# A change to a kernel

A Trainium2 kernel in raw Bass. Each change is traced through the code before it is run; then its result is given, and at the end why.

## The inputs

From the reference program:

~~~python
kernel_name = 'mk_lm_tower_d1_tok_ids768_r4_fb9ed2'
~~~

The reference program's inputs, by name, type and shape:

~~~text
x: int32 [32, 128]
mask_BS_i1_0: int32 [32, 128]
fside_BSS_graph: float32 [32, 128, 128]
L0_tok_tok_emb: float32 [30522, 192]
L0_tok_seg_emb: float32 [2, 192]
L0_tok_pos_emb: float32 [128, 192]
L0_tok_dense_w: float32 [192, 192]
L0_tok_dense_b: float32 [192]
L0_tok_ln_gamma: float32 [192]
L0_tok_ln_beta: float32 [192]
L0_attn_Wq: float32 [192, 768]
L0_attn_bq: float32 [768]
L0_attn_Wk: float32 [192, 768]
L0_attn_bk: float32 [768]
L0_attn_Wv: float32 [192, 768]
L0_attn_bv: float32 [768]
L0_attn_Wo: float32 [768, 192]
L0_attn_bo: float32 [192]
L0_ffn_Wr: float32 [8, 192]
L0_ffn_Wi: float32 [8, 768, 192]
L0_ffn_bi: float32 [8, 768]
L0_ffn_Wo: float32 [8, 192, 768]
L0_ffn_bo: float32 [8, 192]
~~~

## The kernel

This version passes the check below. Parts that the changes do not touch are left out, as marked.

~~~python
import concourse.bass as bass
from concourse import mybir
from contextlib import ExitStack
f32 = mybir.dt.float32
f32r = mybir.dt.float32r
bf16 = mybir.dt.bfloat16
i32 = mybir.dt.int32
u32 = mybir.dt.uint32
ALU = mybir.AluOpType
ACT = mybir.ActivationFunctionType
AX = mybir.AxisListType
P = 128
B, S, D = 32, 128, 192
DC = D // 2
NH, HD = 12, 64
A = NH * HD
HALF = 32
BAND = 2 * HALF + 1
G = 4
NG = B // G
SLOT = HALF + S
PITCH = NH * SLOT
HEAD_PAIRS = ((0, 4), (4, 6))
NE, F = 8, 768
FC = F // P
T = B * S
REGION = T + P
ROW = D + 2
NOWHERE = NE * REGION
TILES = (2 * T + NE * (P - 1)) // P
NO_TOKEN = 2 * T
CONSTANTS = 23
KC = 5
def wait_apart(eng, passed, sem, value):
    if not isinstance(value, int):
        value = eng.to_reg(value)
        eng.wait_ge(passed, 1)
    if not isinstance(value, int) or value > 0:
        eng.wait_ge(sem, value)
def exists(m):
    return not isinstance(m, int) or 0 <= m < B
def wait_count(eng, sem, value):
    if not isinstance(value, int) or value > 0:
        eng.wait_ge(sem, value)
def attention_block(nc, dram, route):
    x_ids, mask, graphT = dram["ids"], dram["mask"], dram["graphT"]
    out, shear, rows = dram["out"], dram["shear"], dram["rows"]
    ctx = ExitStack()
    with ctx:
        def sb(name, shape, dt=f32):
            return ctx.enter_context(nc.sbuf_tensor(name, shape, dt))
        def sem(name):
# ... lines 53 to 66 stand in the diff
        ident = sb("ident", [P, P])
        before = sb("before", [P, P], bf16)
        ones_bf = sb("ones_bf", [P, P], bf16)
        expert_i = sb("expert_i", [P, NE], i32)
        token_i = sb("token_i", [P, B], i32)
        expert_no = sb("expert_no", [P, NE])
        token_no = sb("token_no", [P, B])
        minus_half = sb("minus_half", [P, 1])
        ids = sb("ids", [P, B + G], i32)
        seg_i = sb("seg_i", [P, B + G], i32)
        seg_f = sb("seg_f", [P, B + G])
        ids4 = sb("ids4", [P, G], i32)
# ... lines 79 to 89 stand in the diff
        h_ve = sb("h_ve", [P, 1])
        h_rstd = sb("h_rstd", [P, 1])
        hn = sb("hn", [P, D])
# ... lines 93 to 100 left out
        h_res = sb("h_res", [P, B, D])
        xT = sb("xT", [P, 4, G * S], f32r)
        qT = sb("qT", [P, A // P, G * S])
        kT = sb("kT", [P, A // P, G * S])
        v = sb("v", [P, G, A])
        score = [sb(f"score{k}", [P, NH, S]) for k in range(2)]
        prob = [sb(f"prob{k}", [P, NH, S]) for k in range(2)]
# ... lines 108 to 114 left out
        probT = sb("probT", [P, NH, S])
        oT = sb("oT", [P, A // P, S])
# ... lines 117 to 140 left out
        ps_probT = [ctx.enter_context(nc.psum_tensor(f"ps_probT{i}", [P, 512], f32)) for i in range(2)]
        ps_o = ctx.enter_context(nc.psum_tensor("ps_o", [P, 1024], f32))
        ps_a = ctx.enter_context(nc.psum_tensor("ps_a", [P, 512], f32))
        ps_x = ctx.enter_context(nc.psum_tensor("ps_x", [P, 512], f32))
        ps_score = ps_s[:].rearrange("p (o i s) -> p o i s", o=2, s=S)
        ps_qk = [ps_s[:, 0:512], ps_s[:, 512:1024]]
        ps_oT = ps_o[:, 0:A].rearrange("p (c s) -> p c s", s=S)
        ps_attn = ps_o[:, A:A + D]
        ps_logits = ps_x[:, 0:NE]
        ps_rank = ps_x[:, 16:16 + NE]
        ps_total = ps_x[:, 32:32 + NE]
        ps_agg = ps_a[0:DC, 0:2 * S].rearrange("p (c s) -> p c s", s=S)
# ... lines 153 to 158 stand in the diff
        pad_zero = sem("pad_zero")
        setup_pool = sem("setup_pool")
        setup_dve = sem("setup_dve")
        w_hi = sem("w_hi")
        w_lo = sem("w_lo")
# ... lines 164 to 169 stand in the diff
        proj_mm = sem("proj_mm")
        h0_done = sem("h0_done")
        h0_rstd = sem("h0_rstd")
        hn_done = sem("hn_done")
        h1_done = sem("h1_done")
# ... lines 175 to 205 left out
        x2T_ev = sem("x2T_ev")
        logit_mm = sem("logit_mm")
        choice = sem("choice")
# ... lines 209 to 214 left out
        rowa_free = [sem(f"rowa_free{k}") for k in range(2)]
        rowb_free = [sem(f"rowb_free{k}") for k in range(2)]
        block = ctx.enter_context(nc.Block())
        def bcast(row):
            return bass.AP(row.tensor, row.offset, [[0, P]] + list(row.ap))
        def all_heads(stat, w=BAND):
            return stat[:].unsqueeze(2).broadcast_to([P, NH, w])
        @block.sync
# ... lines 223 to 237 stand in the diff
            sp.dma_start(w_router[:], dram["router"].rearrange("(c p) e -> p c e", p=DC)).then_inc(const_in, 16)
            sp.dma_start(w_o[:], dram["wo"].rearrange("(c p) e -> p c e", p=P)).then_inc(const_in, 16)
            sp.wait_ge(setup_pool, 1)
# ... lines 241 to 245 left out
            def store_h2(m, k):
                wait_apart(sp, setup_pool, h2_done, 3 * m + 1)
                sp.dma_start(out[bass.ds(m * S, S), :], h2[k % 2][:]).then_inc(out_free[k % 2], 16)
            def shift(c, k):
                wait_apart(sp, setup_pool, score_ev, 2 * c + 2)
                sp.dma_start(shear[0:P * PITCH].rearrange("(n h m) -> n h m", h=NH, m=SLOT)[:, :, HALF:SLOT],
                             score[k % 2][:]).then_inc(shear_out, 16)
                wait_apart(sp, setup_pool, shear_out, 16 * c + 16)
                wait_apart(sp, setup_pool, probT_mm, 3 * c - 3)
                sp.dma_start(prob[k % 2][:, :, 0:BAND],
                             bass.AP(shear.tensor, 0, [[PITCH + 1, P], [SLOT, NH], [1, BAND]])).then_inc(band_in, 16)
            def group(g):
                n = 4 * g
                if exists(n + 4):
                    for k in range(G):
                        wait_apart(sp, setup_pool, agg_mm, n + k + 1)
                        load_graph(n + 4 + k, k)
                for k in range(G):
# ... lines 264 to 266 left out
                    if exists(c - 1):
                        wait_apart(sp, setup_pool, band_in, 16 * c)
# ... lines 269 to 278 left out
        def _(pool):
            setup = [0]
            def made(ins):
                setup[0] += 1
                ins.then_inc(setup_pool, 1)
                pool.wait_ge(setup_pool, setup[0])
            made(pool.memset(prob[0][:], 0.0))
            made(pool.memset(ids[:, B:B + G], 0))
            pool.wait_ge(ids_in, 32)
            pool.tensor_copy(ids4[:], ids[:, 0:G]).then_inc(staged, 1)
            pool.wait_ge(staged, 1)
            def gather(k):
                pool.indirect_dma_start(tok[k][:], None, dram["tok_emb"],
# ... lines 292 to 294 left out
            made(pool.memset(seg_i[:, B:B + G], 0))
            made(pool.tensor_copy(seg_f[:], seg_i[:]))
            pool.tensor_copy(seg4[:], seg_f[:, 0:G]).then_inc(staged, 1)
            made(pool.memset(minus_half[:], -0.5))
            made(pool.memset(ident[:], 0.0))
            made(pool.affine_select(out=ident[:], in_=ident[:], compare_op=ALU.not_equal, fill=1.0, base=0,
# ... lines 301 to 307 left out
            made(pool.iota(token_i[:], pattern=[[S, B]], base=0, channel_multiplier=1))
            made(pool.tensor_copy(token_no[:], token_i[:]))
            made(pool.tensor_scalar(route[:], expert_no[:], float(REGION), None, ALU.mult))
            made(pool.memset(ones_bf[:], 1.0))
# ... lines 312 to 334 stand in the diff
                wait_apart(pool, setup_pool, done, 2 * n + 1)
                pool.tensor_tensor(out_[:], ve[:], minus_half[:], ALU.pow).then_inc(done, 1)
            def rstd0(a):
                rstd(h0_done, 3 * a + 3, h_mv, h_ve, h_rstd, 1e-12, h0_rstd, a)
            def affine(a, k):
                wait_apart(pool, setup_pool, hn_done, a + 1)
                pool.tensor_tensor(hg[:], hn[:], gamma[:], ALU.mult).then_inc(h1_done, 1)
                wait_apart(pool, setup_pool, h1_done, 2 * a + 1)
                pool.tensor_tensor(h1[k % 2][:], hg[:], beta[:], ALU.add).then_inc(h1_done, 1)
            def keep(a, k):
                wait_apart(pool, setup_pool, h1_done, 2 * a + 2)
                pool.tensor_tensor(h_res[:, bass.ds(a, 1), :].rearrange("p o d -> p (o d)"), h1[k % 2][:],
                                   attn_bo[:], ALU.add).then_inc(kept, 1)
            def rstd1_(a):
                rstd(h1_stat, 2 * a + 2, mv1, ve1, rstd1, 1e-5, h1_rstd, a)
            def low_part(a, k):
                wait_apart(pool, setup_pool, x_done, 3 * a + 3)
# ... lines 352 to 357 stand in the diff
                pool.tensor_copy(ids4[:], ids[:, bass.ds(4 * g + 8, G)]).then_inc(staged, 1)
                wait_apart(pool, setup_pool, staged, 2 * g + 5)
            def subtract_max(n, k):
                wait_apart(pool, setup_pool, max_done, 2 * n + 2)
# ... lines 362 to 365 left out
            def scatter(n, k):
                wait_apart(pool, setup_pool, placed, 9 * n + 9)
                pool.tensor_copy(row_a[k % 2][:, D + 1:D + 2], token_no[:, bass.ds(n, 1)]).then_inc(row_done, 1)
                wait_apart(pool, setup_pool, rowb_x, n + 1)
                pool.tensor_copy(row_b[k % 2][:, D + 1:D + 2], token_no[:, bass.ds(n, 1)]).then_inc(row_done, 1)
                wait_apart(pool, setup_pool, row_done, 2 * n + 2)
# ... lines 372 to 386 stand in the diff
                gather(k)
            def group(g):
                n = 4 * g
# ... lines 390 to 393 left out
                for k in range(G):
# ... lines 395 to 397 left out
                    if more and k == 0:
                        embed(a, 0)
                    if more and k:
                        low_part(a + (0, 0, 1, 3)[k], (0, 0, 1, 3)[k])
                    if more and k == 2:
                        affine(a + 2, 2)
                    if exists(c - 4):
                        scatter(c - 4, k)
                    if more and k < 2:
                        embed(a + k + 1, k + 1)
                        rstd0(a + k)
                        affine(a + k, k)
                    if more and k == 2:
                        rstd1_(a + 2)
                        rstd0(a + 3)
# ... lines 413 to 417 left out
                    if more and k == 1:
# ... lines 419 to 421 left out
                        embed(a + 3, 3)
                    if more and k == 2:
                        affine(a + 3, 3)
                        keep(a + 2, 2)
                        low_part(a + 2, 2)
                        rstd1_(a + 3)
                        keep(a + 3, 3)
# ... lines 429 to 439 left out
            for k in range(2):
                pool.wait_ge(rowa_free[k], 16 * (B // 2 + 1))
                pool.wait_ge(rowb_free[k], 16 * (B // 2 + 1))
        @block.scalar
        def _(act):
            for m, raw in (("q", qT), ("k", kT), ("v", v)):
                w, flat = dram["w" + m], raw[:].rearrange("p a b -> p (a b)")
                act.dma_start(flat[:, 0:A], w[0:P]).then_inc(w_in[m], 16)
                act.dma_start(flat[0:64, A:2 * A], w[P:D]).then_inc(w_in[m], 16)
                act.dma_start(flat[64:P, A:2 * A], w[0:64]).then_inc(w_in[m], 16)
# ... lines 450 to 460 stand in the diff
                               ACT.Copy).then_inc(xt_ev, 1)
            def high(m, raw):
                act.wait_ge(w_in[m], 16 * 6)
                act.activation(w_split[m][:, 0:3, :].rearrange("p c n -> p (c n)"),
                               raw[:].rearrange("p a b -> p (a b)")[:, 0:3 * A], ACT.Copy).then_inc(w_hi, 1)
                i = "qkv".index(m)
                for p in (64, 96):
                    act.activation(bias_hi[p:p + 1, i, :], bias_row[m][p:p + 1, :], ACT.Copy).then_inc(w_hi, 1)
            def qk(g, t):
                act.wait_ge(qk_mm[0], 6 * g + t + 1)
                j = 2 * t
                dst = (qT if j < 6 else kT)[:, j % 6, :]
                act.activation(dst, ps_qk[0], ACT.Copy).then_inc(qk_ev[0], 1)
            def v_low(n, k):
                act.wait_ge(v_mm[0], n + 1)
                act.activation(v[:, k, 0:A // 2], ps_v[0][:, 0:A // 2], ACT.Copy).then_inc(v_ev[0], 1)
            def scores(n, k, units=(0, 1)):
# ... lines 478 to 480 left out
                for u in units:
                    i0, i1 = HEAD_PAIRS[u]
                    act.wait_ge(score_mm, 2 * n + u + 1)
                    act.activation(by_bank[:, :, i0:i1, :], ps_score[:, :, 0:i1 - i0, :], ACT.Copy).then_inc(score_ev, 1)
            def exps(n, k):
# ... lines 486 to 488 left out
                act.activation(e_zero[:], band_max0[:], ACT.Exp, scale=-1.0).then_inc(exp_done, 1)
            def prob_t2(n, k):
                act.wait_ge(probT_mm, 3 * n + 3)
                act.activation(probT[:, 8:12, :], ps_probT[(3 * k + 2) % 2][:].rearrange("p (h s) -> p h s", s=S),
                               ACT.Copy).then_inc(probT2_ev, 1)
            def fill(n, k):
                act.wait_ge(norm_done, 5 * n + 4)
                act.activation(prob[k % 2][:, :, BAND:S], all_heads(p_zero, S - BAND), ACT.Copy).then_inc(fill_done, 1)
            def copy_row(n, k):
                act.wait_ge(x2_done, n + 1)
                act.wait_ge(rowb_free[k % 2], 8 * (n - k) + 16 * (k // 2) + 16)
                act.activation(row_b[k % 2][:, 0:D], row_a[k % 2][:, 0:D], ACT.Copy).then_inc(rowb_x, 1)
            def o_t(n, half):
                act.wait_ge(oT_mm, 2 * n + half + 1)
                c0, c1 = ((0, 4), (4, 6))[half]
                act.activation(oT[:, c0:c1, :], ps_oT[:, c0:c1, :], ACT.Copy).then_inc(oT_ev, 1)
            def x2_t(n):
                act.wait_ge(x2T_mm, n + 1)
                act.activation(x2T[:], ps_x2T, ACT.Copy).then_inc(x2T_ev, 1)
# ... lines 508 to 522 stand in the diff
                qk(0, t)
            def group(g):
                n = 4 * g
                a = n + 4
                more = exists(a)
# ... lines 528 to 538 stand in the diff
                        agg(a + (0, 1, 3)[k])
                    if exists(c - 2):
# ... lines 541 to 543 left out
                        x_t(a + 2, 2)
                    if exists(c - 2):
# ... lines 546 to 553 stand in the diff
                        qk(g + 1, 0)
                    if exists(c - 1):
# ... lines 556 to 568 stand in the diff
            group(NG - 1)
            group(NG)
        @block.vector
# ... lines 572 to 580 stand in the diff
                dve.bn_aggr(h_mv[:], h_stats[:]).then_inc(h0_done, 1)
            def norm0(a):
                dve.wait_ge(h0_rstd, 2 * a + 2)
                dve.tensor_scalar(hn[:], h0[:], h_mv[:, 0:1], h_rstd[:, 0:1], ALU.subtract, ALU.mult).then_inc(hn_done, 1)
            def stat1(a, k):
                dve.wait_ge(h1_done, 2 * a + 2)
                dve.bn_stats(stats1[:], h1[k % 2][:]).then_inc(h1_stat, 1)
                wait_apart(dve, setup_pool, h1_stat, 2 * a + 1)
                dve.bn_aggr(mv1[:], stats1[:]).then_inc(h1_stat, 1)
            def x_parts(a, k):
                dve.wait_ge(h1_rstd, 2 * a + 2)
                if k >= 2 or not isinstance(a, int):
                    dve.wait_ge(xt_mm, a - 1)
                cat = x_cat[k % 2][:].rearrange("p c s -> p (c s)")
                dve.tensor_scalar(cat[:, 0:D].bitcast(f32r), h1[k % 2][:], mv1[:, 0:1], rstd1[:, 0:1],
                                  ALU.subtract, ALU.mult).then_inc(x_done, 1)
                dve.tensor_scalar(cat[:, 2 * D:2 * D + 64].bitcast(f32r), h1[k % 2][:, P:D], mv1[:, 0:1], rstd1[:, 0:1],
                                  ALU.subtract, ALU.mult).then_inc(x_done, 1)
                dve.tensor_scalar(x_full[:], h1[k % 2][:], mv1[:, 0:1], rstd1[:, 0:1],
                                  ALU.subtract, ALU.mult).then_inc(x_done, 1)
            def low(m, raw):
                i = "qkv".index(m)
                flat = raw[:].rearrange("p a b -> p (a b)")
                dve.wait_ge(w_hi, 3 * i + 3)
                dve.tensor_tensor(w_split[m][:, 3, :], flat[:, 0:A], w_split[m][:, 0, :].bitcast(f32),
                                  ALU.subtract).then_inc(w_lo, 1)
                dve.tensor_tensor(w_split[m][0:64, 4, :], flat[0:64, A:2 * A], w_split[m][0:64, 1, :].bitcast(f32),
                                  ALU.subtract).then_inc(w_lo, 1)
                dve.memset(w_split[m][64:P, 4, :].bitcast(f32), 0.0).then_inc(w_lo, 1)
                dve.wait_ge(w_lo, 5 * i + 3)
                dve.tensor_copy(w_split[m][64:65, 4, :], bias_hi[64:65, i, :].bitcast(f32)).then_inc(w_lo, 1)
                dve.tensor_tensor(w_split[m][96:97, 4, :], bias_row[m][96:97, :], bias_hi[96:97, i, :].bitcast(f32),
                                  ALU.subtract).then_inc(w_lo, 1)
            def qk(g, t):
                dve.wait_ge(qk_mm[1], 6 * g + t + 1)
                j = 2 * t + 1
                dst = (qT if j < 6 else kT)[:, j % 6, :]
                dve.tensor_copy(dst, ps_qk[1]).then_inc(qk_ev[1], 1)
# ... lines 619 to 657 left out
            def choose(n):
                dve.wait_ge(logit_mm, n + 1)
                dve.tensor_copy(logits[:], ps_logits).then_inc(choice, 1)
                wait_apart(dve, setup_pool, choice, 8 * n + 1)
                dve.max(top[:], logits[:]).then_inc(choice, 1)
                wait_apart(dve, setup_pool, choice, 8 * n + 2)
                dve.max_index(top_i[:], top[:], logits[:]).then_inc(choice, 1)
                dve.wait_ge(choice, 8 * n + 3)
                dve.tensor_copy(top_f[:], top_i[:, 0:2]).then_inc(choice, 1)
                dve.wait_ge(choice, 8 * n + 4)
                dve.tensor_scalar(is_1[:], expert_no[:], top_f[:, 0:1], None, ALU.is_equal).then_inc(choice, 1)
                dve.tensor_scalar(is_2[:], expert_no[:], top_f[:, 1:2], None, ALU.is_equal).then_inc(choice, 1)
                dve.wait_ge(choice, 8 * n + 6)
                dve.tensor_tensor(is_any[:], is_1[:], is_2[:], ALU.add).then_inc(choice, 1)
                dve.tensor_tensor(gap[:], top[:, 1:2], top[:, 0:1], ALU.subtract).then_inc(choice, 1)
            def place(n, k):
                dve.wait_ge(rank_mm, n + 1)
                dve.wait_ge(rank_free, n + 1)
                dve.tensor_tensor(where[:], ps_rank, route[:], ALU.add).then_inc(placed, 1)
                dve.tensor_tensor(route[:], ps_total, route[:], ALU.add).then_inc(rank_free, 1)
                dve.wait_ge(placed, 9 * n + 1)
                dve.tensor_tensor(pick1[:], where[:], is_1[:], ALU.mult).then_inc(placed, 1)
                dve.tensor_tensor(pick2[:], where[:], is_2[:], ALU.mult).then_inc(placed, 1)
                dve.wait_ge(placed, 9 * n + 3)
                dve.tensor_reduce(pos_f[:, 0:1], pick1[:], AX.X, ALU.add).then_inc(placed, 1)
                dve.tensor_reduce(pos_f[:, 1:2], pick2[:], AX.X, ALU.add).then_inc(placed, 1)
                dve.wait_ge(placed, 9 * n + 5)
                dve.wait_ge(rowb_free[k % 2], 8 * (n - k) + 16 * (k // 2) + 16)
                dve.tensor_copy(pos[k % 2][:], pos_f[:]).then_inc(placed, 1)
                dve.wait_ge(e_gap_done, n + 1)
                dve.tensor_scalar(one_e[:], e_gap[:], 1.0, None, ALU.add).then_inc(placed, 1)
                dve.wait_ge(placed, 9 * n + 7)
                dve.reciprocal(row_a[k % 2][:, D:D + 1], one_e[:]).then_inc(placed, 1)
                dve.wait_ge(placed, 9 * n + 8)
                dve.tensor_tensor(row_b[k % 2][:, D:D + 1], row_a[k % 2][:, D:D + 1], e_gap[:], ALU.mult).then_inc(placed, 1)
# ... lines 693 to 706 stand in the diff
                n = 4 * g
                a = n + 4
                more = exists(a)
                for k in range(G):
                    c = n + k
# ... lines 712 to 730 stand in the diff
                        stat1(a + 2, 2)
# ... lines 732 to 747 stand in the diff
                        residual(a + 2, 2)
                    if more and k < 3:
                        stat1(a + first, first)
                    if more and k == 3:
                        for t in range(2, 6):
                            qk(g + 1, t)
# ... lines 754 to 756 left out
            group(NG - 1)
            group(NG)
# ... lines 759 to 784 stand in the diff
            TERMS = ((0, 0), (1, 1), (2, 2), (0, 3), (3, 4))
            def qk(g, j):
                bank, t = j % 2, j // 2
                if t == 0:
                    pe.wait_ge(xt_ev, 4 * g + 4)
                if t:
                    pe.wait_ge(qk_ev[bank], 6 * g + t)
                elif not isinstance(g, int) or g:
                    pe.wait_ge(score_ev, 8 * g)
                m = "q" if j < 6 else "k"
                for i, (cx, cw) in enumerate(TERMS):
                    mm = pe.matmul(ps_qk[bank], w_split[m][:, cw, (j % 6) * P:(j % 6 + 1) * P], xT[:, cx, :],
                                   start=i == 0, stop=i == KC - 1)
                mm.then_inc(qk_mm[bank], 1)
            def values(n, k, half):
                for i, (cx, cw) in enumerate(TERMS):
                    mm = pe.matmul(ps_v[half][:, 0:A // 2], xT[:, cx, k * S:(k + 1) * S],
                                   w_split["v"][:, cw, half * (A // 2):(half + 1) * (A // 2)],
                                   start=i == 0, stop=i == KC - 1)
                mm.then_inc(v_mm[half], 1)
            def values_low(n, k, mixed):
                pe.wait_ge(h0_done, 3 * mixed - 2)
                if exists(n - 4):
                    pe.wait_ge(x2T_ev, n - 3)
                values(n, k, 0)
            def values_high(n, k, turned):
                pe.wait_ge(xt_ev, turned)
# ... lines 812 to 814 left out
            def scores(g, k, u):
# ... lines 816 to 822 left out
                for i in range(i0, i1):
                    for o in range(2):
                        mm = pe.matmul(ps_score[:, o, i - i0, :], qT[64 * o:64 * o + 64, i, k * S:(k + 1) * S],
                                       kT[64 * o:64 * o + 64, i, k * S:(k + 1) * S], start=True, stop=True)
                mm.then_inc(score_mm, 1)
            def turn_prob(n, k, u):
# ... lines 829 to 836 left out
                for h in range(4 * u, 4 * u + 4):
                    mm = pe.transpose(ps_probT[i % 2][:, (h % 4) * S:(h % 4 + 1) * S], prob[k % 2][:, h, :], ident[:])
                mm.then_inc(probT_mm, 1)
            def weigh(n, k, u):
# ... lines 841 to 849 left out
                for h in range(4 * u, 4 * u + 4):
                    r = 64 * (h % 2)
                    mm = pe.matmul(ps_oT[r:r + 64, h // 2, :], v[:, k, h * HD:(h + 1) * HD], probT[:, h, :],
                                   start=True, stop=True)
                if u:
                    mm.then_inc(oT_mm, 1)
            def output(n):
                pe.wait_ge(oT_ev, 2 * n + 2)
                for c in range(A // P):
                    mm = pe.matmul(ps_attn, oT[:, c, :], w_o[:, c, :], start=c == 0, stop=c == A // P - 1)
                mm.then_inc(attn_mm, 1)
            def turn_x2(n, k, mixed):
                pe.wait_ge(x2_done, n + 1)
                pe.wait_ge(h0_done, 3 * mixed - 2)
                if exists(n + 3):
                    pe.wait_ge(v_ev[0], n + 4)
                for c in range(2):
                    mm = pe.transpose(ps_x2T[:, c, :], row_a[k % 2][:, c * DC:(c + 1) * DC], ident[:])
                mm.then_inc(x2T_mm, 1)
            def router(n, turned):
                pe.wait_ge(x2T_ev, n + 1)
                pe.wait_ge(xt_ev, turned)
                if exists(n + 3):
                    pe.wait_ge(v_ev[1], n + 4)
                pe.wait_ge(rank_free, n + 1)
                for c in range(2):
                    mm = pe.matmul(ps_logits, x2T[:, c, :], w_router[:, c, :], start=c == 0, stop=c == 1)
                mm.then_inc(logit_mm, 1)
            def rank(n):
# ... lines 879 to 892 stand in the diff
            pe.wait_ge(w_lo, 15)
            def group(g):
                n = 4 * g
                a = n + 4
                more = exists(a)
                for k in range(G):
# ... lines 899 to 907 stand in the diff
                    if exists(c):
                        scores(g, k, 0)
                    if exists(c - 4):
                        rank(c - 4)
                    if exists(c):
                        values_low(c, k, mixed[k])
                    if exists(c - 2):
# ... lines 915 to 951 stand in the diff
                group(g)
            group(NG - 1)
            group(NG)
def expert_block(nc, dram, route):
    out, rows = dram["out"], dram["rows"]
    ctx = ExitStack()
    with ctx:
        def sb(name, shape, dt=f32):
            return ctx.enter_context(nc.sbuf_tensor("ffn_" + name, shape, dt))
        def sem(name):
            return ctx.enter_context(nc.semaphore("ffn_" + name))
        w_in = sb("w_in", [DC + 1, NE, 2, F])
        w_out = sb("w_out", [P, NE, FC, D])
        out_b = sb("out_b", [P, NE, D])
        ident = sb("ident2", [P, P])
# ... lines 967 to 997 left out
        ps_xT = ctx.enter_context(nc.psum_tensor("ps_xT", [P, 512], f32))
        ps_h = [ctx.enter_context(nc.psum_tensor(f"ps_h{k}", [P, 1024], f32)) for k in range(2)]
        ps_hT = ctx.enter_context(nc.psum_tensor("ps_hT", [P, 1024], f32))
        ps_y = ctx.enter_context(nc.psum_tensor("ps_y", [P, 512], f32))
# ... lines 1002 to 1043 left out
        def _(pool):
# ... lines 1045 to 1061 left out
            def add(t, k):
# ... lines 1063 to 1160 left out
        def _(pe):
            pe.wait_ge(made_d, DVE_MADE)
            def turn_x(t, k, kx):
                pe.wait_ge(x_in[kx], 16 * (t // RING) + 16 if isinstance(t, int) else 4 * (t - kx) + 16)
                for c in range(2):
                    mm = pe.transpose(ps_xT[0:DC, (2 * k + c) * P:(2 * k + c + 1) * P], x[kx][:, c * DC:(c + 1) * DC], ident[:])
                mm.then_inc(xT_mm, 1)
            def up(t, k):
                e = pe.value_load(expert_of[0:1, bass.ds(t, 1)], min_val=0, max_val=NE - 1)
                pe.wait_ge(xT_ev, t + 1)
                for c0, c1 in ((0, 512), (512, F)):
                    for c in range(2):
                        rows_ = DC + c
                        mm = pe.matmul(ps_h[k][:, c0:c1], xT[k][0:rows_, c, :],
# ... lines 1175 to 1177 left out
            def turn_h(t, k):
                for half, (c0, c1) in enumerate(((0, 4), (4, 6))):
                    if half == 0:
                        pe.wait_ge(gelu_done, t + 1)
                    for c in range(c0, c1):
                        mm = pe.transpose(ps_hT[:, c * P:(c + 1) * P], h[k][:, c * P:(c + 1) * P], ident[:])
                    mm.then_inc(hT_mm, 1)
            def down(t, k):
                e = pe.value_load(expert_of[0:1, bass.ds(t, 1)], min_val=0, max_val=NE - 1)
                for c in range(FC):
                    if c in (0, 4):
                        pe.wait_ge(hT_ev, 2 * t + (1 if c == 0 else 2))
                    mm = pe.matmul(ps_y[:, k * 256:k * 256 + D], hT[:, c, :],
# ... lines 1191 to 1219 left out
def kernel(x, mask_BS_i1_0, fside_BSS_graph, L0_tok_tok_emb, L0_tok_seg_emb, L0_tok_pos_emb, L0_tok_dense_w,
# ... lines 1221 to 1226 left out
    def turned(a, *axes):
# ... lines 1228 to 1240 left out
    dram = {n: nc.dram_tensor(f"in_{n}", a.shape, mb.dt.from_np(a.dtype), kind="ExternalInput").ap()
            for n, a in arrays.items()}
    dram["out"] = nc.dram_tensor("out_rows", (T, D), f32, kind="ExternalOutput").ap()
    dram["shear"] = nc.dram_tensor("shear", (P * PITCH + HALF,), f32, kind="Internal").ap()
    dram["rows"] = nc.dram_tensor("rows", (NOWHERE + P, ROW), f32, kind="Internal").ap()
# ... lines 1246 to 1248 left out
~~~

## The check

Each version is built for the chip and then run in the instruction-level simulator with its race detector on. The run must end, and the outputs must be finite and agree with the reference within bounds. A version can fail by a data race, a semaphore race, a deadlock, NaN or inf, wrong values, a read of memory that it has not written, or a refusal by the build. The simulator fills memory that was never written with NaN and refuses most reads of bytes that still belong to an earlier tile.

## Change 1, to the kernel above

~~~diff
--- before.py
+++ after.py
@@ -53,14 +53,13 @@
             return ctx.enter_context(nc.semaphore(name))
         w_split = {m: sb(f"w{m}_split", [P, KC, A], f32r) for m in "qkv"}
         w_o = sb("w_o", [P, A // P, D])
-        w_dense = sb("w_dense", [DC, 2, D])
+        w_dense = sb("w_dense", [DC + 1, 2, D])
         w_router = sb("w_router", [DC, 2, NE])
         bias_row = {m: sb(f"bias_{m}", [P, A]) for m in "qkv"}
         bias_hi = sb("bias_hi", [P, 3, A], f32r)
         seg0_pos = sb("seg0_pos", [P, D])
         seg_diff = sb("seg_diff", [P, D])
         seg0 = sb("seg0", [P, D])
-        dense_b = sb("dense_b", [P, D])
         gamma = sb("gamma", [P, D])
         beta = sb("beta", [P, D])
         attn_bo = sb("attn_bo", [P, D])
@@ -79,11 +78,10 @@
         seg4 = sb("seg4", [P, G])
         tok = [sb(f"tok{k}", [P, D]) for k in range(G)]
         graph = [sb(f"graph{k}", [P, S]) for k in range(G)]
-        seg_part = sb("seg_part", [P, D])
-        seg_part2 = sb("seg_part2", [P, D])
+        seg_part = [sb(f"seg_part{k}", [P, D]) for k in range(2)]
+        seg_pos = [sb(f"seg_pos{k}", [P, D]) for k in range(2)]
         emb = [sb(f"emb{k}", [P, D]) for k in range(2)]
-        emb_b = [sb(f"emb_b{k}", [P, D]) for k in range(2)]
-        aggT = sb("aggT", [DC, 2, S])
+        aggT = sb("aggT", [DC + 1, 2, S])
         h0 = sb("h0", [P, D])
         h_stats = sb("h_stats", [P, 6])
         h_mv = sb("h_mv", [P, 2])
@@ -153,6 +151,8 @@
         ps_x2T = ps_agg
         ps_proj = ps_a[:, 2 * S:2 * S + D]
         ps_v = [ps_a, ps_x]
+        emb_in = sem("emb_in")
+        dense_in = sem("dense_in")
         const_in = sem("const_in")
         ids_in = sem("ids_in")
         w_in = {m: sem(f"w{m}_in") for m in "qkv"}
@@ -164,6 +164,7 @@
         graph_in = [sem(f"graph_in{k}") for k in range(G)]
         tok_in = [sem(f"tok_in{k}") for k in range(G)]
         staged = sem("staged")
+        seg_done = sem("seg_done")
         emb_done = sem("emb_done")
         agg_mm = sem("agg_mm")
         agg_ev = sem("agg_ev")
@@ -223,15 +224,16 @@
         def _(sp):
             sp.dma_start(ids[:, 0:B], x_ids).then_inc(ids_in, 16)
             sp.dma_start(seg_i[:, 0:B], mask).then_inc(ids_in, 16)
-            sp.dma_start(seg0_pos[:], dram["pos_emb"]).then_inc(const_in, 16)
-            sp.dma_start(seg0[:], bcast(dram["seg_emb"][0])).then_inc(const_in, 16)
-            sp.dma_start(seg_diff[:], bcast(dram["seg_emb"][1])).then_inc(const_in, 16)
-            sp.dma_start(dense_b[:], bcast(dram["dense_b"])).then_inc(const_in, 16)
+            sp.dma_start(seg0_pos[:], dram["pos_emb"]).then_inc(emb_in, 16)
+            sp.dma_start(seg0[:], bcast(dram["seg_emb"][0])).then_inc(emb_in, 16)
+            sp.dma_start(seg_diff[:], bcast(dram["seg_emb"][1])).then_inc(emb_in, 16)
             def load_graph(n, k):
                 sp.dma_start(graph[k][:], graphT[n]).then_inc(graph_in[k], 16)
-            for k in range(G):
+            load_graph(0, 0)
+            sp.dma_start(w_dense[0:DC], dram["dense_w"].rearrange("(c p) e -> p c e", p=DC)).then_inc(dense_in, 16)
+            sp.dma_start(w_dense[DC:DC + 1, 1, :], dram["dense_b"].rearrange("(o n) -> o n", o=1)).then_inc(dense_in, 16)
+            for k in range(1, G):
                 load_graph(k, k)
-            sp.dma_start(w_dense[:], dram["dense_w"].rearrange("(c p) e -> p c e", p=DC)).then_inc(const_in, 16)
             sp.dma_start(gamma[:], bcast(dram["ln_gamma"])).then_inc(const_in, 16)
             sp.dma_start(beta[:], bcast(dram["ln_beta"])).then_inc(const_in, 16)
             sp.dma_start(attn_bo[:], bcast(dram["attn_bo"])).then_inc(const_in, 16)
@@ -312,23 +314,18 @@
             made(pool.memset(before[:], 1.0))
             made(pool.affine_select(out=before[:], in_=before[:], compare_op=ALU.is_ge, fill=0.0, base=-1,
                                     pattern=[[1, P]], channel_multiplier=-1))
-            pool.wait_ge(const_in, 16 * 10)
+            pool.wait_ge(emb_in, 16 * 3)
             made(pool.tensor_tensor(seg0_pos[:], seg0_pos[:], seg0[:], ALU.add))
             made(pool.tensor_tensor(seg_diff[:], seg_diff[:], seg0[:], ALU.subtract))
             assert setup[0] == CONSTANTS
-            for i, free in enumerate(rowa_free + rowb_free):
-                pool.dma_start(rows[NOWHERE + i:NOWHERE + i + 1, 0:P], ident[0:1, :]).then_inc(free, 16)
             def embed(a, k):
                 wait_apart(pool, setup_pool, agg_mm, a - 1)
                 wait_apart(pool, setup_pool, h0_done, 3 * a - 5)
-                pool.tensor_scalar(seg_part[:], seg_diff[:], seg4[:, k:k + 1], None, ALU.mult).then_inc(emb_done, 1)
-                wait_apart(pool, setup_pool, emb_done, 4 * a + 1)
-                pool.tensor_tensor(seg_part2[:], seg_part[:], seg0_pos[:], ALU.add).then_inc(emb_done, 1)
-                wait_apart(pool, setup_pool, emb_done, 4 * a + 2)
+                wait_apart(pool, setup_pool, seg_done, a + 1)
+                pool.tensor_tensor(seg_pos[k % 2][:], seg_part[k % 2][:], seg0_pos[:], ALU.add).then_inc(emb_done, 1)
+                wait_apart(pool, setup_pool, emb_done, 2 * a + 1)
                 wait_apart(pool, setup_pool, tok_in[k], 4 * (a - k) + 16)
-                pool.tensor_tensor(emb[k % 2][:], tok[k][:], seg_part2[:], ALU.add).then_inc(emb_done, 1)
-                wait_apart(pool, setup_pool, emb_done, 4 * a + 3)
-                pool.tensor_tensor(emb_b[k % 2][:], emb[k % 2][:], dense_b[:], ALU.add).then_inc(emb_done, 1)
+                pool.tensor_tensor(emb[k % 2][:], tok[k][:], seg_pos[k % 2][:], ALU.add).then_inc(emb_done, 1)
             def rstd(var_sem, value, mv, ve, out_, eps, done, n):
                 wait_apart(pool, setup_pool, var_sem, value)
                 pool.tensor_scalar(ve[:], mv[:, 1:2], eps, None, ALU.add).then_inc(done, 1)
@@ -352,6 +349,7 @@
                 flat = x_cat[k % 2][:].rearrange("p c s -> p (c s)")
                 pool.tensor_tensor(flat[:, D:2 * D], x_full[:], flat[:, 0:D], ALU.subtract).then_inc(x_lo, 1)
             def stage_seg(g):
+                wait_apart(pool, setup_pool, seg_done, 4 * g + 4)
                 pool.tensor_copy(seg4[:], seg_f[:, bass.ds(4 * g + 4, G)]).then_inc(staged, 1)
                 wait_apart(pool, setup_pool, staged, 2 * g + 4)
             def stage_ids(g):
@@ -372,15 +370,22 @@
                 for row, free, c in ((row_a, rowa_free, 0), (row_b, rowb_free, 1)):
                     pool.indirect_dma_start(rows, bass.IndirectOffsetOnAxis(ap=pos[k % 2][:, c:c + 1], axis=0),
                                             row[k % 2][:], None).then_inc(free[k % 2], 16)
-            pool.wait_ge(staged, 2)
-            for k in range(G):
-                embed(k, k)
-                rstd0(k)
-                affine(k, k)
-                rstd1_(k)
-                low_part(k, k)
-                keep(k, k)
-            pool.wait_ge(emb_done, 4 * G)
+            for k in range(G + 2):
+                if k < G:
+                    embed(k, k)
+                if 0 < k <= G:
+                    rstd0(k - 1)
+                if 1 < k:
+                    rstd1_(k - 2)
+                if 0 < k <= G:
+                    affine(k - 1, k - 1)
+                if 1 < k:
+                    low_part(k - 2, k - 2)
+                if 0 < k <= G:
+                    keep(k - 1, k - 1)
+            for i, free in enumerate(rowa_free + rowb_free):
+                pool.dma_start(rows[NOWHERE + i:NOWHERE + i + 1, 0:P], ident[0:1, :]).then_inc(free, 16)
+            pool.wait_ge(emb_done, 2 * G)
             pool.tensor_copy(ids4[:], ids[:, G:2 * G]).then_inc(staged, 1)
             pool.wait_ge(staged, 3)
             for k in range(G):
@@ -450,11 +455,14 @@
                 act.dma_start(flat[:, 2 * A:3 * A], w[64:D]).then_inc(w_in[m], 16)
                 for p in (64, 96):
                     act.dma_start(bias_row[m][p:p + 1, :], dram["b" + m].rearrange("(o n) -> o n", o=1)).then_inc(w_in[m], 16)
+            def segment(a, k):
+                wait_count(act, emb_done, 2 * a - 3)
+                act.activation(seg_part[k % 2][:], seg_diff[:], ACT.Copy, scale=seg4[:, k:k + 1]).then_inc(seg_done, 1)
             def agg(a):
                 act.wait_ge(agg_mm, a + 1)
                 if not isinstance(a, int) or a:
                     act.wait_ge(proj_mm, a)
-                act.activation(aggT[:], ps_agg, ACT.Copy).then_inc(agg_ev, 1)
+                act.activation(aggT[0:DC], ps_agg, ACT.Copy).then_inc(agg_ev, 1)
             def x_t(a, k):
                 act.wait_ge(xt_mm, a + 1)
                 act.activation(xT[:, :, k * S:(k + 1) * S], ps_x[:].rearrange("p (c s) -> p c s", s=S),
@@ -508,15 +516,21 @@
             def exp_gap(n):
                 act.wait_ge(choice, 8 * n + 8)
                 act.activation(e_gap[:], gap[:], ACT.Exp).then_inc(e_gap_done, 1)
+            act.wait_ge(setup_pool, CONSTANTS)
+            act.wait_ge(staged, 2)
+            segment(0, 0)
+            segment(1, 1)
             agg(0)
             high("q", qT)
+            segment(2, 2)
             agg(1)
+            high("k", kT)
+            segment(3, 3)
             x_t(0, 0)
-            high("k", kT)
             agg(2)
             x_t(1, 1)
+            high("v", v)
             agg(3)
-            high("v", v)
             x_t(2, 2)
             x_t(3, 3)
             for t in range(6):
@@ -528,11 +542,18 @@
                 for k in range(G):
                     c = n + k
                     k1, k2, k3 = (k + 3) % G, (k + 2) % G, (k + 1) % G
+                    if more and k == 0:
+                        act.wait_ge(staged, 2 * g + 4)
+                        segment(a, 0)
+                    if more and k < 3:
+                        segment(a + k + 1, k + 1)
                     if exists(c):
                         scores(c, k, (0,))
                         v_low(c, k)
                     if exists(c - 1):
                         exps(c - 1, k1)
+                    if exists(c - 3):
+                        x2_t(c - 3)
                     if exists(c):
                         scores(c, k, (1,))
                     if more and k < 3:
@@ -546,8 +567,6 @@
                         o_t(c - 2, 1)
                     if more and k:
                         x_t(a + (0, 0, 1, 3)[k], (0, 0, 1, 3)[k])
-                    if exists(c - 3):
-                        x2_t(c - 3)
                     if more and k == 1:
                         agg(a + 2)
                     if more and k == 3:
@@ -556,13 +575,10 @@
                         fill(c - 1, k1)
                     if exists(c - 3):
                         copy_row(c - 3, k3)
-                    if more and k == 3:
-                        for t in range(1, 5):
-                            qk(g + 1, t)
-                    if exists(c - 3):
                         exp_gap(c - 3)
                     if more and k == 3:
-                        qk(g + 1, 5)
+                        for t in range(1, 6):
+                            qk(g + 1, t)
             group(0)
             with act.Fori(1, NG - 1) as g:
                 group(g)
@@ -572,9 +588,8 @@
         def _(dve):
             def residual(a, k):
                 dve.wait_ge(proj_mm, a + 1)
-                dve.wait_ge(emb_done, 4 * a + 4)
                 wait_count(dve, hn_done, a)
-                dve.tensor_tensor(h0[:], ps_proj, emb_b[k % 2][:], ALU.add).then_inc(h0_done, 1)
+                dve.tensor_tensor(h0[:], ps_proj, emb[k % 2][:], ALU.add).then_inc(h0_done, 1)
                 dve.wait_ge(h0_done, 3 * a + 1)
                 dve.bn_stats(h_stats[:], h0[:]).then_inc(h0_done, 1)
                 wait_apart(dve, setup_pool, h0_done, 3 * a + 2)
@@ -693,14 +708,19 @@
             dve.sem_inc(rank_free, 1)
             for s_ in out_free:
                 dve.sem_inc(s_, 16)
+            dve.memset(aggT[DC:DC + 1], 1.0).then_inc(setup_dve, 1)
             dve.wait_ge(setup_pool, CONSTANTS)
-            for k in range(G):
-                residual(k, k)
-                norm0(k)
-                stat1(k, k)
-                x_parts(k, k)
-                if k < 3:
-                    low("qkv"[k], (qT, kT, v)[k])
+            for k in range(G + 1):
+                if k < G:
+                    residual(k, k)
+                if k:
+                    stat1(k - 1, k - 1)
+                if k < G:
+                    norm0(k)
+                if k:
+                    x_parts(k - 1, k - 1)
+                if k in (1, 2, 3):
+                    low("qkv"[k - 1], (qT, kT, v)[k - 1])
             for t in range(6):
                 qk(0, t)
             def group(g):
@@ -712,19 +732,19 @@
                     k1, k2, k3 = (k + 3) % G, (k + 2) % G, (k + 1) % G
                     if exists(c - 1):
                         maximum(c - 1, k1)
-                    if more and k:
-                        x_parts(a + (0, 0, 1, 3)[k], (0, 0, 1, 3)[k])
                     if exists(c - 2):
                         prob_t(c - 2, k2, 0)
                         prob_t(c - 2, k2, 1)
-                    if more and k == 2:
-                        norm0(a + 2)
                     if exists(c - 4):
                         place(c - 4, k)
                     if exists(c - 3):
                         norm2(c - 3, k3)
+                    if more and k == 2:
+                        norm0(a + 2)
                     if exists(c):
                         v_high(c, k)
+                    if more and k:
+                        x_parts(a + (0, 0, 1, 3)[k], (0, 0, 1, 3)[k])
                     if exists(c - 1):
                         normalise(c - 1, k1)
                     if more and k == 2:
@@ -732,16 +752,16 @@
                     if more and k < 3:
                         first = (0, 1, 3)[k]
                         residual(a + first, first)
+                    if exists(c - 3):
+                        choose(c - 3)
                     if more and k == 3:
                         qk(g + 1, 0)
+                    if more and k < 3:
+                        norm0(a + first)
                     if exists(c - 2):
                         residual2(c - 2, k2)
-                    if more and k < 3:
-                        norm0(a + first)
                     if more and k == 3:
                         qk(g + 1, 1)
-                    if exists(c - 3):
-                        choose(c - 3)
                     if more and k == 2:
                         x_parts(a + 2, 2)
                     if more and k == 1:
@@ -759,26 +779,28 @@
         @block.tensor
         def _(pe):
             def mix(a, k, c):
-                pe.wait_ge(emb_done, 4 * a + 3)
+                pe.wait_ge(emb_done, 2 * a + 2)
                 pe.wait_ge(graph_in[k], 4 * (a - k) + 16)
                 wait_count(pe, h0_done, 3 * a - 2)
                 if c is not None:
                     pe.wait_ge(v_ev[0], c + 1)
                     if exists(c - 3):
-                        pe.wait_ge(x2T_ev, c - 3 + (k == 2))
+                        pe.wait_ge(x2T_ev, c - 2)
                 for c in range(2):
                     mm = pe.matmul(ps_agg[:, c, :], emb[k % 2][:, c * DC:(c + 1) * DC], graph[k][:], start=True, stop=True)
                 mm.then_inc(agg_mm, 1)
             def project(a):
                 pe.wait_ge(agg_ev, a + 1)
                 for c in range(2):
-                    mm = pe.matmul(ps_proj, aggT[:, c, :], w_dense[:, c, :], start=c == 0, stop=c == 1)
+                    mm = pe.matmul(ps_proj, aggT[0:DC + c, c, :], w_dense[0:DC + c, c, :], start=c == 0, stop=c == 1)
                 mm.then_inc(proj_mm, 1)
             def turn_x(a, k, c=None):
                 pe.wait_ge(x_lo, a + 1)
                 wait_count(pe, xt_ev, a)
                 if c is not None:
                     pe.wait_ge(v_ev[1], c + 1)
+                    if exists(c - 3):
+                        pe.wait_ge(choice, 8 * c - 23)
                 for c in range(4):
                     mm = pe.transpose(ps_x[:, c * S:(c + 1) * S], x_cat[k % 2][:, c, :], ident[:])
                 mm.then_inc(xt_mm, 1)
@@ -879,14 +901,16 @@
                 pe.wait_ge(choice, 8 * n + 7)
                 pe.matmul(ps_rank, before[:], is_any[:], start=True, stop=True)
                 pe.matmul(ps_total, ones_bf[:], is_any[:], start=True, stop=True).then_inc(rank_mm, 1)
-            pe.wait_ge(const_in, 16 * 10)
             pe.wait_ge(setup_pool, CONSTANTS)
-            for k in range(G):
-                mix(k, k, None)
-                project(k)
-                if k:
-                    turn_x(k - 1, k - 1)
-            turn_x(3, 3)
+            pe.wait_ge(setup_dve, 1)
+            pe.wait_ge(dense_in, 32)
+            for k in range(G + 2):
+                if k < G:
+                    mix(k, k, None)
+                    project(k)
+                if 1 < k:
+                    turn_x(k - 2, k - 2)
+            pe.wait_ge(const_in, 16 * 5)
             pe.wait_ge(w_lo, 10)
             for j in range(12):
                 qk(0, j)
@@ -899,9 +923,7 @@
                     c = n + k
                     k2, k3 = (k + 2) % G, (k + 1) % G
                     mixed = [a + j for j in (0, 1, 3, 4)] if more else [B] * 4
-                    mixed_after = [a + j for j in (1, 2, 4, 4)] if more else [B] * 4
                     turned = [a + j for j in (0, 0, 1, 2)] if more else [B] * 4
-                    turned_after = [a + j for j in (0, 1, 2, 4)] if more else [B] * 4
                     if exists(c - 2):
                         turn_prob(c - 2, k2, 0)
                         turn_prob(c - 2, k2, 1)
@@ -915,37 +937,36 @@
                         weigh(c - 2, k2, 0)
                     if exists(c):
                         values_high(c, k, turned[k])
+                    if exists(c - 3):
+                        turn_x2(c - 3, k3, mixed[k])
+                    if exists(c):
                         scores(g, k, 1)
                     if more and k < 3:
                         mix(a + (0, 1, 3)[k], (0, 1, 3)[k], c)
-                    if more and k == 3:
-                        turn_x(a + 2, 2, c)
                     if exists(c - 2):
                         turn_prob(c - 2, k2, 2)
+                    if exists(c - 3):
+                        router(c - 3, turned[k])
+                    if exists(c - 2):
                         weigh(c - 2, k2, 1)
                     if more and k < 3:
                         project(a + (0, 1, 3)[k])
+                    if more and k == 3:
+                        turn_x(a + 2, 2, c)
                     if exists(c - 2):
                         weigh(c - 2, k2, 2)
                     if more and k:
                         turn_x(a + (0, 0, 1, 3)[k], (0, 0, 1, 3)[k], c)
-                    if exists(c - 3):
-                        turn_x2(c - 3, k3, mixed_after[k])
                     if more and k == 3:
                         qk(g + 1, 0)
                         qk(g + 1, 1)
                     if exists(c - 2):
                         output(c - 2)
-                    if more and k == 3:
-                        qk(g + 1, 2)
                     if more and k == 1:
                         mix(a + 2, 2, c)
-                    if exists(c - 3):
-                        router(c - 3, turned_after[k])
-                    if more and k == 1:
                         project(a + 2)
                     if more and k == 3:
-                        for j in range(3, 12):
+                        for j in range(2, 12):
                             qk(g + 1, j)
             group(0)
             with pe.Fori(1, NG - 1) as g:
~~~

### Trace

1. Hunks in order.
 - Allocations: `w_dense` and `aggT` grow to 97 partitions. `dense_b`, `seg_part2` and `emb_b` go. `seg_part` and `seg_pos` become pairs.
 - Semaphores: `emb_in`, `dense_in` and `seg_done` are new.
 - SP: loads are split over `emb_in` (3), `dense_in` (2) and `const_in` (the rest), with graph 0 first.
 - Pool: the wait on `const_in` becomes one on `emb_in`. `embed` has two steps, `stage_seg` waits on `seg_done`, the prologue is skewed, and the `rows` DMAs move later.
 - ACT: `segment` is new, `agg` writes `aggT[0:DC]`, and the prologue and group are reordered.
 - DVE: `residual` reads `emb`, a ones row is set in `aggT`, and the prologue and group are reordered.
 - PE: `project` contracts 96 then 97 rows, `turn_x` gains a `choice` wait, and the prologue is skewed by two. The group moves `turn_x2` and `router`.

2. The bias row. DC = 96. `dve.memset(aggT[DC:DC + 1], 1.0)` starts at partition 96, a quadrant start, and increments `setup_dve`. PE waits `setup_dve` 1 before any `project`. `w_dense[DC:DC + 1, 1, :]` and the weights signal `dense_in` twice, so 32 means both landed. Chunk 0 reads rows 0:96 and chunk 1 rows 0:97, so row 96 of chunk 0 of `w_dense`, never written, is never read. `agg` writes rows 0:96 only, so the ones stay.

3. `segment` and its two slots. It reads `seg_diff` after `setup_pool` 23 and `seg4` after `staged` 2, the copy into `seg4`. For a = 2 it waits `emb_done` 1, which is embed 0's first add, the reader of `seg_part[0]`. For a = 3 it waits 3, which is embed 1's first add. For a = 4, `wait_count(act, emb_done, 5)` covers embed 2's first add. The slots are covered.
 `stage_seg(0)` overwrites `seg4` after `seg_done` 4, when segments 0 to 3 have read it. The next increment makes `staged` 4, which is what ACT awaits (`2 * g + 4`) in group 0. For g = 1 the numbers are 8 and 6. These counts agree.

4. `embed`. Embed 2 waits `agg_mm` 1 and `h0_done` 1, so mix 0 and residual 0's add have read `emb[0]` before it is overwritten. The old DVE wait for `emb_done` 4a+4 is gone, but `proj_mm` a+1 follows `agg_ev`, `agg_mm` and `emb_done` 2a+2. That is the final add, so the removed wait is covered through the chain.

5. The removed Pool wait. It was `pool.wait_ge(const_in, 16 * 10)` and covered `gamma`, `beta` and `attn_bo`. The count now: those three, `w_router` and `w_o` make five, matching PE's `16 * 5`. Pool waits only `emb_in` 48. Does anything order `affine(0)`, which reads `gamma`, after the load? It waits `hn_done` 1, behind which stand `h0_rstd`, `h0_done`, `proj_mm`, `agg_ev`, `dense_in` and `graph_in[0]`. None is incremented by the `gamma` load. The Trainium skill's DMA page says completion is not FIFO for an issuing engine, so queue order does not help; `gamma` is also issued after the loads awaited. PE's later `const_in` wait comes after its prologue. On the printed lines `affine` and `keep` read the three tensors with no order, though the loads are issued at the start and would probably land early. The middle lines of Pool's setup are left out.

6. The skewed prologue across ACT and PE: can each engine's queue order be satisfied?
 PE runs:
 - k = 0: mix 0, project 0.
 - k = 1: mix 1, project 1.
 - k = 2: mix 2, project 2, then `turn_x(0)` (`if 1 < k: turn_x(k - 2, k - 2)`).

 ACT runs segment 0, segment 1, agg 0, high q, segment 2, agg 1, high k, segment 3, `x_t(0, 0)`, agg 2, `x_t(1, 1)`, high v, agg 3.

7. Values by hand. mix 0 waits `emb_done` 2, and embed 0 supplies it. agg 0 raises `agg_ev` to 1, and project 0 raises `proj_mm` to 1. mix 1 needs `emb_done` 4 and `h0_done` 1; both arrive. agg 1 raises `agg_ev` to 2, and project 1 raises `proj_mm` to 2. Segments 2 and 3 pass with `emb_done` 1 and 3. mix 2 needs `emb_done` 6 and `h0_done` 4; embed 2 and residual 1 supply them.
 Now project 2 executes `pe.wait_ge(agg_ev, a + 1)`, that is 3. The only increment to 3 is agg 2 on ACT. ACT stands at `x_t(0, 0)`, whose first line is `act.wait_ge(xt_mm, a + 1)`, that is 1. `xt_mm` is incremented only by `turn_x`, and the first `turn_x` follows project 2 on PE. PE waits for ACT's agg 2, and ACT waits for PE's `turn_x(0)`.

8. Could either engine step past its wait? Each wait precedes the later work in its own program, and no conditional skips it: a is the Python integer 0 or 2. TensorE's pull-ahead of weight loads does not carry a transpose past an earlier wait. The earlier order had `turn_x(0)` at k = 1, before project 2, so ACT's unchanged order of `x_t(0, 0)` before agg 2 worked. The cycle closes with no timing involved.

9. Remaining places. The steady loop puts `turn_x2` before `scores(g, k, 1)`, and ACT's `x2_t` before its second `scores`, which match. `turn_x` waits `choice` 8c-23 = 8(c-3)+1, the copy that empties `ps_logits` for c-3, protecting bank `ps_x`. `mix` waits `x2T_ev` c-2, ACT's copy of the transpose of c-3 out of `ps_x2T`, before writing `ps_a`. The `rows` DMAs move to after the prologue and still precede the scatters. None of this is reached.

10. Weighing. Two faults stand: the unordered reads of `gamma`, `beta` and `attn_bo`, and the PE–ACT cycle. `affine(0)` does come before the point where the engines stop, so a detector that reports at the access could name the race. The reads would most likely come after landing in time, however, while the cycle stops every schedule. The forecast is a deadlock in the prologue, PE at `agg_ev` 3 and ACT at `xt_mm` 1, with a data race as the second possibility.

Verdict before the run: it deadlocks (chance of passing: 2 in 100).

### Result

The version failed with a data race.

~~~text
RaceCondition: Single-core race (core 0)
READ(gamma) without proper synchronization with prior op WRITE(gamma) that updates const_in to 16, but this READ only waited on const_in >= 0. The prior op is SDMA packets on HWDGE queue of SP (qSPDynamicHW) engines 0,1,2,3,4,5,6,7,8,9,10,11,12,13,14,15 (#11 on engine 0).
Prior Instruction I-63 :  SP DMACopy out=[dt.float32@gamma_set:[[192, 128], [1, 192]]] in=[dt.float32@in_ln_gamma_set:[[0, 128], [1, 192]]] queue=qSPDynamicHW mode=Copy oob_is_err=True cce_op=AluOpType.bypass single_packet=False ant_dge_precooked=True  update:S[const_in]+=16
Current Instruction I-421 :  PL TensorTensor wait:S[hn_done]>=1 out=[dt.float32@hg_set:[[192, 128], [1, 192]]] in=[dt.float32@hn_set:[[192, 128], [1, 192]], dt.float32@gamma_set:[[192, 128], [1, 192]]] op=AluOpType.mult  update:S[h1_done]++1
~~~

## Trying a fix

Step 5 found this: I-63 is SP's `gamma` load, whose `const_in` += 16 I-421, `affine(0)`, never awaits. One wait for 80 before `affine` also covers `beta` and `attn_bo`. Step 7's cycle is mended too, with its twin, `x_t(1, 1)` before `agg(3)`.

~~~diff
--- before.py
+++ after.py
@@ -379,4 +379,6 @@
                     rstd1_(k - 2)
                 if 0 < k <= G:
+                    if k == 1:
+                        pool.wait_ge(const_in, 16 * 5)
                     affine(k - 1, k - 1)
                 if 1 < k:
@@ -527,9 +529,9 @@
             high("k", kT)
             segment(3, 3)
+            agg(2)
             x_t(0, 0)
-            agg(2)
-            x_t(1, 1)
             high("v", v)
             agg(3)
+            x_t(1, 1)
             x_t(2, 2)
             x_t(3, 3)
~~~

Five loads raise `const_in` to 80 without needing Pool, so the wait ends and orders all three tensors. ACT then follows PE: `agg(2)` before `x_t(0, 0)`, `agg(3)` before `x_t(1, 1)`. Recounting the prologue's waits on all four engines finds no cycle left. The risks are the reordered steady loop, whose left-out Pool lines likely fit, and other increments of `setup_dve`, which could make PE's wait for 1 too small. Chance of passing: 66 in 100.

The patched version passed the check.

The pass confirms that the two hunks together close the race and let the prologue end; neither ran alone, so the cycle is proven from the code only, and the patched version was not run on a chip. It cures the fault. Pool's `affine(0)` now also waits for `w_router` and `w_o`, which it does not read, and ACT's first two `x_t` calls stand behind later `agg` calls. The forecast's "left-out Pool lines likely fit" was a guess.

## Why change 1 failed

The deciding rule is in the Trainium skill's DMA page: only the completion semaphore orders a DMA's data before a reader, and completion is not FIFO per issuing engine. Before the change, Pool's wait counted all ten loads, so every later reader on Pool stood behind it. With five loads sharing one semaphore, only the full 80 proves that a given three have landed. A chip could read `gamma` before it lands; how often is not run.

The trace in hindsight. Step 5 found the race exactly; step 10 went wrong in ranking it second because the "reads would most likely come after landing in time". Landing time was assumed to matter to a check that asks whether a wait orders the pair. Step 10 itself noted that `affine(0)` comes before the stall: on Pool it follows `rstd0(0)` at k = 1 and needs `norm0(0)`, whereas the cycle needs PE at `project(2)`, which stands behind `mix(2)` and so behind `embed(2)`, and Pool runs `embed(2)` after `affine(0)`. The unordered read holds on every schedule and is met first.

The cycle of steps 6 to 8 stands in the code, but the failing run ended before it, so the stall itself was not run. The trace missed its twin: `project(3)` needs `agg_ev` 4, `agg(3)` stood behind `x_t(1, 1)`, and `turn_x(1)` follows `project(3)`. Moving `agg(2)` alone would have left that one; the patched version reorders both pairs to match PE's order.

To carry over. When a change splits one load semaphore into several, list every later reader of each loaded tensor, moved or not, and find the wait, its own or one that it stands behind, that proves that load complete. A race detector that judges by waits reports such a read if it comes before a deadlock, however early the load probably lands.
